# A change to a kernel

A Trainium2 kernel in raw Bass. Each change is traced through the code before it is run; then its result is given, and at the end why.

## The inputs

From the reference program:

~~~python
kernel_name = 'mk_seq_preln_d1_jaxref_r8_c82277'
_drawn_inputs = setup_inputs
def setup_inputs(seed: int=0):
    np.random.seed(seed)
    _w = jnp.asarray
    def _L0_attn_setup():
        import jax, jax.numpy as jnp
        import numpy as np
        D_ATT_IN = 128
        NUM_HEADS = 16
        D_Q = 64
        D_V = 64
        D_MODEL = 128
        def _trunc_normal(key, shape, std):
            return jax.random.truncated_normal(key, -3.0, 3.0, shape, dtype=jnp.float32) * std
        key = jax.random.key(seed)
        k_x, k_q, k_k, k_v, k_o = jax.random.split(key, 5)
        def init_w(k, out_f, in_f):
            s = np.sqrt(2.0 / (in_f + out_f))
            return _trunc_normal(k, (out_f, in_f), s)
        return {'in_features': jax.random.normal(k_x, (4, 256, D_ATT_IN), dtype=jnp.float32), 'w_q': init_w(k_q, NUM_HEADS * D_Q, D_ATT_IN), 'w_k': init_w(k_k, NUM_HEADS * D_Q, D_ATT_IN), 'w_v': init_w(k_v, NUM_HEADS * D_V, D_ATT_IN), 'w_o': init_w(k_o, D_MODEL, NUM_HEADS * D_V)}
    _L0_attn_in = _L0_attn_setup()
    def _L0_ffn_setup():
        import jax, jax.numpy as jnp
        import numpy as np
        E, K, D, H = (8, 2, 128, 256)
        B, S = (1, 128)
        def _grouped_swiglu(x_sorted, counts, w1, w2, w3):
            if hasattr(jax.lax, 'ragged_dot'):
                gs = counts.astype(jnp.int32)
                h = jax.nn.silu(jax.lax.ragged_dot(x_sorted, w1, gs)) * jax.lax.ragged_dot(x_sorted, w3, gs)
                return jax.lax.ragged_dot(h, w2, gs)
            pos = jnp.arange(x_sorted.shape[0])
            eid = jnp.searchsorted(jnp.cumsum(counts), pos, side='right')
            out = jnp.zeros((x_sorted.shape[0], w2.shape[-1]), x_sorted.dtype)
            for e in range(w1.shape[0]):
                xm = jnp.where((eid == e)[:, None], x_sorted, 0.0)
                he = jax.nn.silu(xm @ w1[e]) * (xm @ w3[e])
                out = out + he @ w2[e]
            return out
        key = jax.random.key(seed)
        k0, k1, k2, k3, k4 = jax.random.split(key, 5)
        sD = 1.0 / np.sqrt(D)
        sH = 1.0 / np.sqrt(H)
        return {'hidden_states': jax.random.normal(k0, (B, S, D), jnp.float32), 'gate_w': jax.random.normal(k1, (E, D), jnp.float32) * sD, 'w1': jax.random.normal(k2, (E, D, H), jnp.float32) * sD, 'w2': jax.random.normal(k3, (E, H, D), jnp.float32) * sH, 'w3': jax.random.normal(k4, (E, D, H), jnp.float32) * sD}
    _L0_ffn_in = _L0_ffn_setup()
    _d = {'L0_attn_in_features': _L0_attn_in['in_features'], 'L0_attn_w_q': _L0_attn_in['w_q'], 'L0_attn_w_k': _L0_attn_in['w_k'], 'L0_attn_w_v': _L0_attn_in['w_v'], 'L0_attn_w_o': _L0_attn_in['w_o'], 'L0_ffn_gate_w': _L0_ffn_in['gate_w'], 'L0_ffn_w1': _L0_ffn_in['w1'], 'L0_ffn_w2': _L0_ffn_in['w2'], 'L0_ffn_w3': _L0_ffn_in['w3']}
    _x0 = _d['L0_attn_in_features']
    _d['L0_attn_in_features'] = jax.random.normal(jax.random.fold_in(jax.random.key(seed), 1), (4, 1024, 128), dtype=_x0.dtype)
    del _x0
    return _d
def setup_inputs(seed=0):
    import zlib
    import numpy as np
    out = dict(_drawn_inputs(seed))
    spreads = {}
    factors = {}
    for name, (base, spread) in spreads.items():
        noise = np.random.default_rng([zlib.crc32(name.encode()), seed]).standard_normal(out[name].shape)
        drawn = base * np.exp(spread * noise) if base else spread * noise
        out[name] = jnp.asarray(drawn.astype(out[name].dtype))
    for name, factor in factors.items():
        out[name] = (out[name] * factor).astype(out[name].dtype)
    return out
~~~

## The kernel

This version passes the check below. Parts that the changes do not touch are left out, as marked.

~~~python
from contextlib import ExitStack
import numpy as np
import concourse.bass as bass
from concourse import mybir
P = 128
B, S, D = 4, 1024, 128
E, H, K = 8, 256, 2
F_ATT = 1024
EPS = 1e-5
N_TOK = B * S
QT = S // P
N_TILES = B * QT
HALF_QT = QT // 2
ORDER = list(range(HALF_QT))
for _b in range(B):
    for _i in range(HALF_QT):
        late = [_b * QT + HALF_QT + _i]
        early = [(_b + 1) * QT + _i] if _b + 1 < B else []
        ORDER += late + early if _b == 0 else early + late
assert sorted(ORDER) == list(range(N_TILES))
FC = F_ATT // P
GROUPS = [(a, 4) for a in range(0, N_TILES, 4)]
MOST = max(n for _, n in GROUPS)
NG = len(GROUPS)
ROWS_RING = 16
# ... lines 26 to 31 stand in the diff
OUT_LANES = 2 * LANES
MOST_TILES = (K * N_TOK + E * (P - 1)) // P
NT = -(-MOST_TILES // LANES) * LANES
SPARE = NT - K * N_TOK // P
HALF = 4
ROWS_HALF = K * P * sum(n for _, n in GROUPS[:HALF + 1])
NT0 = (ROWS_HALF - E * (P - 1)) // P // LANES * LANES
LISTS = [(0, NT0), (NT0, NT)]
NEAR = 16
FAR, LATER = 6, 64
LEVELS = (HALF, FAR, len(GROUPS) - 1)
SEG = len(LEVELS) * E
# ... lines 44 to 58 left out
FIN = 4
# ... lines 60 to 70 left out
    return [(a, FIN)] if apart == 2 and c < NF - 1 else [(a, 2), (a + apart, 2)]
assert all(sorted(ORDER[c * FIN:(c + 1) * FIN]) == [n + i for n, z in pieces(c) for i in range(z)] for c in range(NF))
XT_LEAD, TV_LEAD, S_LEAD = 3, 2, 1
STAT1_GROUP, STAT1_EARLY = 4, 12
# ... lines 75 to 81 stand in the diff
    ALU, ACT, AX = mybir.AluOpType, mybir.ActivationFunctionType, mybir.AxisListType
    ds = bass.ds
    xs = nc.dram_tensor("expert_rows", (XS_ROWS, ROW), f32, kind="Internal").ap()
    yb = nc.dram_tensor("choice_rows", (YB_ROWS, D), f32, kind="Internal").ap()
    ctx = ExitStack()
    with ctx:
        def sb(name, shape, dt=f32):
            return ctx.enter_context(nc.sbuf_tensor(name, shape, dt))
        def pb(name):
            return ctx.enter_context(nc.psum_tensor(name, [P, 512], f32))
        def sem(name):
            return ctx.enter_context(nc.semaphore(name))
        X = sb("X", [P, N_TILES, VG])
# ... lines 95 to 98 left out
        A_sb, M_sb = sb("A_sb", [P, P]), sb("M_sb", [P, VG + E])
# ... lines 100 to 102 left out
        identf, identb = sb("identf", [P, P]), sb("identb", [P, P], bf16)
        maskb = sb("maskb", [P, P], bf16)
        before = sb("before", [P, P], bf16)
# ... lines 106 to 112 stand in the diff
        TL = sb("TL", [P, N_TILES, P + VG])
        first = N_TILES * (P + VG) - 4 * F_ATT
        TLf = TL[:, :, :].rearrange("p t c -> p (t c)")
# ... lines 116 to 121 left out
        negmax, rowsum, rinv = (sb(n, [P, N_TILES]) for n in ("negmax", "rowsum", "rinv"))
# ... lines 123 to 126 left out
        rows = sb("rows", [P, ROWS_RING, K, ROW])
        top, topi = sb("top", [P, N_TILES, 8]), sb("topi", [P, N_TILES, 8], u32)
        dtop, dlog, elog = (sb(n, [P, N_TILES, 8]) for n in ("dtop", "dlog", "elog"))
        esum, einv = sb("esum", [P, N_TILES]), sb("einv", [P, N_TILES])
# ... lines 131 to 137 stand in the diff
        cnt, cnti, ntiles = sb("cnt", [1, NL, E]), sb("cnti", [1, NL, E], i32), sb("ntiles", [1, NL, E], i32)
        ntf, zeros = sb("ntf", [1, NL, E]), sb("zeros", [1, SEG])
        cum = sb("cum", [1, SEG + 1])
        taken = sb("taken", [1, E + 1])
        base = sb("base", [1, SEG + 1])
        new, jump, step = (sb(n, [1, SEG]) for n in ("new", "jump", "step"))
        pad0 = sb("pad0", [1, E], i32)
        iotat = sb("iotat", [1, NT])
# ... lines 146 to 157 left out
        pS = [ctx.enter_context(nc.psum_tensor(f"scores{i}", [P, 1024], f32)) for i in range(2)]
        pT, (pM, pO) = [pb("turned0"), pb("turned1")], [pb("mixed"), pb("weighed")]
        bank = [pS[0][:, 0:512], pS[0][:, 512:], pS[1][:, 0:512], pS[1][:, 512:], *pT, pM, pO]
        x_head, x_next, x_mid, x_tail, x_far = sem("x_head"), sem("x_next"), sem("x_mid"), sem("x_tail"), sem("x_far")
        wqk_lo_in, wqk_hi_in, wv_in, wo_in, gw_in, w_in = sem("wqk_lo_in"), sem("wqk_hi_in"), sem("wv_in"), sem("wo_in"), sem("gw_in"), sem("w_in")
        const0, ident_rdy, consts, pads_rdy = sem("const0"), sem("ident_rdy"), sem("consts"), sem("pads_rdy")
        A_mm, woT_mm, M_mm, gwT_mm = sem("A_mm"), sem("woT_mm"), sem("M_mm"), sem("gwT_mm")
        A_rdy, M_rdy, gwT_rdy = sem("A_rdy"), sem("M_rdy"), sem("gwT_rdy")
        gsum_rdy, gmean_rdy, gwc_rdy = sem("gsum_rdy"), sem("gmean_rdy"), sem("gwc_rdy")
        MT_mm, MT_rdy, MG_mm, MG_rdy = sem("MT_mm"), sem("MT_rdy"), sem("MG_mm"), sem("MG_rdy")
        xg_rdy = sem("xg_rdy")
        sd1_rdy, dtop_rdy = sem("sd1_rdy"), sem("dtop_rdy")
        woT_lo_rdy, woT_hi_rdy = sem("woT_lo_rdy"), sem("woT_hi_rdy")
        bn1_rdy, mv1_rdy, ve1_rdy, rstd1_rdy = sem("bn1_rdy"), sem("mv1_rdy"), sem("ve1_rdy"), sem("rstd1_rdy")
        bn2_rdy, mv2_rdy, ve2_rdy, rstd2_rdy = sem("bn2_rdy"), sem("mv2_rdy"), sem("ve2_rdy"), sem("rstd2_rdy")
        xn_rdy, xx_mm, xx_ev, tl_mm, tl_ev = sem("xn_rdy"), sem("xx_mm"), sem("xx_ev"), sem("tl_mm"), sem("tl_ev")
        s_mm, max_rdy, p_rdy = sem("s_mm"), sem("max_rdy"), sem("p_rdy")
# ... lines 175 to 181 stand in the diff
        listing, list_rdy, pad0_rdy, padded = sem("listing"), sem("list_rdy"), sem("pad0_rdy"), sem("padded")
        xt_in = [sem(f"xt_in{j}") for j in range(LANES)]
        y_out = [sem(f"y_out{q}") for q in range(OUT_LANES)]
        xT_mm, xT_rdy, h_mm, sil_rdy, g_rdy = sem("xT_mm"), sem("xT_rdy"), sem("h_mm"), sem("sil_rdy"), sem("g_rdy")
        ycol_rdy = sem("ycol_rdy")
        Wt_rdy, y_mm, y_rdy = sem("Wt_rdy"), sem("y_mm"), sem("y_rdy")
        y_zero, low_rdy, lowf_rdy, pick_rdy, sown_mm = (
            sem("y_zero"), sem("low_rdy"), sem("lowf_rdy"), sem("pick_rdy"), sem("sown_mm"))
        sum2 = sem("sum2")
        assert NF - N_EARLY == LAG
# ... lines 192 to 198 stand in the diff
        def blocks(u):
            return token_tile(u) % QT + 1
        def first_key(u):
            return token_tile(u) // QT * QT
        def chunks(u):
            return sum(-(-blocks(v) // 4) for v in range(u))
        def token_tile(u):
            return ORDER[u]
        def group_at(s, lag):
            return next((gr for gr, (a, n) in enumerate(GROUPS) if a + n - 1 + lag == s), None)
        def wait(eng, semaphore, count):
            if count > 0:
                eng.wait_ge(semaphore, count)
        def has_xx(s):
            return is_tile(s + XT_LEAD)
        def has_tl(s):
            return is_tile(s + TV_LEAD)
        def n_xx(s):
# ... lines 217 to 226 stand in the diff
        LAST = NF - 1
        FIRST_STORE = N_TILES + LAG + 1
        def turned(t):
            return range(min(2 * t + 2, t + LEAD), min(2 * t + 4, t + LEAD + 1, NT))
        yv = yb[0:K * N_TOK, :].rearrange("(k c p i) d -> p k c i d", k=K, c=NF, i=FIN)
# ... lines 232 to 238 stand in the diff
            xv = x.rearrange("b (i p) d -> p b i d", p=P)
            Xv = X[:, :, 0:D].rearrange("p (b i) d -> p b i d", b=B)
            sp.dma_start(wo_sb, w_o).then_inc(wo_in, 16)
            H2 = HALF_QT // 2
            sp.dma_start(Xv[:, 0, 0:HALF_QT, :], xv[:, 0, 0:HALF_QT, :]).then_inc(x_head, 16)
# ... lines 244 to 251 left out
            sp.dma_start(Xv[:, 1, HALF_QT:, :], xv[:, 1, HALF_QT:, :]).then_inc(x_tail, 16)
# ... lines 253 to 258 left out
            sp.wait_ge(pads_rdy, N_PADS)
# ... lines 260 to 320 left out
        def _(pool):
            nc.gpsimd.memset(identf[:, :], 0.0).then_inc(const0, 1)
            pool.wait_ge(const0, 1)
            nc.gpsimd.affine_select(out=identf[:, :], in_=identf[:, :], compare_op=ALU.not_equal, fill=1.0,
                                    base=0, pattern=[[-1, P]], channel_multiplier=1).then_inc(ident_rdy, 1)
# ... lines 326 to 334 left out
            def pad_constants():
                nc.gpsimd.memset(padrows[:, :, :], 0.0).then_inc(const0, 1)
                pool.wait_ge(const0, 2)
                nc.gpsimd.iota(padrows[:, :, COL_DEST].bitcast(u32), [[P, E + SPARE]], base=K * N_TOK,
                               channel_multiplier=1).then_inc(pads_rdy, 1)
            def mask_constants():
                nc.gpsimd.memset(maskb[:, :], 0.0).then_inc(const0, 1)
                nc.gpsimd.memset(onesb[:, :], 1.0).then_inc(consts, 1)
                pool.wait_ge(const0, 3)
                pool.wait_ge(consts, 2)
                nc.gpsimd.affine_select(out=maskb[:, :], in_=maskb[:, :], compare_op=ALU.is_ge, fill=MASK,
                                        base=0, pattern=[[-1, P]], channel_multiplier=1).then_inc(consts, 1)
                nc.gpsimd.tensor_copy(identb[:, :], identf[:, :]).then_inc(consts, 1)
                nc.gpsimd.affine_select(out=before[:, :], in_=onesb[:, :], compare_op=ALU.is_gt, fill=0.0,
                                        base=0, pattern=[[1, P]], channel_multiplier=-1).then_inc(consts, 1)
                nc.gpsimd.memset(seen[:, 0, :], 0.0).then_inc(consts, 1)
            def routing_constants():
                for k in range(K):
                    D_ = dests[:, :, k].bitcast(u32)
                    for c in (0, NF - 1):
                        n = CHUNKS[c][0]
                        nc.gpsimd.iota(D_[:, n:n + FIN], [[1, FIN]], base=k * N_TOK + c * FIN * P,
                                       channel_multiplier=FIN).then_inc(pads_rdy, 1)
                    for c in range(1, NF - 1, 2):
                        n = CHUNKS[c][0]
                        nc.gpsimd.iota(D_[:, n:n + 2 * FIN].rearrange("p (h c j) -> p h c j", h=2, c=2),
                                       [[2, 2], [FIN * P, 2], [1, 2]], base=k * N_TOK + c * FIN * P,
# ... lines 362 to 369 stand in the diff
                               allow_small_or_imprecise_dtypes=True).then_inc(pads_rdy, 1)
                nc.gpsimd.memset(zeros[:, :], 0.0).then_inc(pads_rdy, 1)
                nc.gpsimd.memset(cum[:, :], 0.0).then_inc(pads_rdy, 1)
                nc.gpsimd.memset(taken[:, :], 0.0).then_inc(pads_rdy, 1)
                nc.gpsimd.memset(base[:, :], 0.0).then_inc(pads_rdy, 1)
                nc.gpsimd.memset(wcol[:, 0:LIST0].bitcast(f32), 0.0).then_inc(pads_rdy, 1)
                nc.gpsimd.memset(rows[:, :, :, D:ROW], 0.0).then_inc(pads_rdy, 1)
            def scatter(gr, u, k):
                if (u, k) == (GROUPS[gr][0], 0):
                    pool.wait_ge(row_rdy, gr + 1)
                nc.gpsimd.indirect_dma_start(
                    xs, bass.IndirectOffsetOnAxis(ap=slots[:, u, k:k + 1], axis=0),
                    rows[:, u % ROWS_RING, k, :], None).then_inc(scattered[gr], 16)
            def store(r, q):
                pool.wait_ge(y_rdy, r * OUT_LANES + q + 1)
# ... lines 385 to 393 left out
            waiting = []
# ... lines 395 to 398 left out
            for u0 in range(STAT1_GROUP, STAT1_EARLY, STAT1_GROUP):
                rstd_1(u0)
            for s in range(LAST_SLOT + 1):
                u = s + STAT1_EARLY
                if is_tile(u) and u % STAT1_GROUP == STAT1_GROUP - 1:
                    rstd_1(u - STAT1_GROUP + 1)
                if waiting and is_tile(s):
                    pool.wait_ge(xx_ev, n_xx(s))
                    scatter(*waiting.pop(0))
                if is_tile(s - X1_LAG) and s <= N_TILES:
                    rstd_2(s - X1_LAG)
                if s == N_TILES:
                    rstd_2(N_TILES - 1)
                gr = group_at(s, PLACE_LAG)
                if gr is not None:
                    a, n = GROUPS[gr]
                    waiting += [(gr, v, k) for v in range(a, a + n) for k in range(K)]
                if waiting and is_tile(s):
                    pool.wait_ge(pt_ev, chunks(s + 1))
                    scatter(*waiting.pop(0))
                if waiting and is_tile(s + 1) and blocks(s) > 4:
                    pool.wait_ge(p_rdy, s + 2)
                    scatter(*waiting.pop(0))
                if waiting and s >= N_TILES:
                    pool.wait_ge(sil_rdy, s - N_TILES + 1)
                    scatter(*waiting.pop(0))
                if s == FIRST_STORE:
                    pool.wait_ge(y_zero, 16 * K)
                if s >= FIRST_STORE:
                    store(0, s - FIRST_STORE)
                elif waiting and s > N_TILES:
                    pool.wait_ge(g_rdy, s - N_TILES)
                    scatter(*waiting.pop(0))
            for t in range(LAST_SLOT + 1 - FIRST_STORE, NT0):
                store(t // OUT_LANES, t % OUT_LANES)
                if waiting:
                    pool.wait_ge(sil_rdy, t + LAG + 2)
                    scatter(*waiting.pop(0))
            with pool.Fori(NT0 // OUT_LANES, (NT - 1) // OUT_LANES) as r:
                for q in range(OUT_LANES):
                    store(r, q)
# ... lines 440 to 462 stand in the diff
                for c in range(0, w, 512):
                    n = min(512, w - c) // P
                    keys = XX[:, k0 + c // P:k0 + c // P + n, :]
# ... lines 466 to 478 stand in the diff
            def turn(u):
                pe.wait_ge(p_rdy, u + 1)
                for c in range(chunks(u + 1) - chunks(u)):
                    n = chunks(u) + c
                    wait(pe, pt_ev, n - 1)
                    for kt in range(4 * c, min(4 * c + 4, blocks(u))):
                        i = nc.tensor.transpose(pT[n % 2][:, kt % 4 * P:(kt % 4 + 1) * P],
                                                Pr[:, u % 2, kt * P:(kt + 1) * P], identf[:, :])
                    i.then_inc(pt_mm, 1)
# ... lines 488 to 500 stand in the diff
                mm(R_, before[:, :], chosen[:, a:a + n, :], start=False, stop=True).then_inc(rank_mm, 1)
            def weigh(u):
                pe.wait_ge(pt_ev, chunks(u + 1))
                if u < N_TILES - 1:
                    wait(pe, x1_rdy, u)
                for kt in range(blocks(u)):
                    i = mm(weighed(u), PT[:, u % 2, kt * P:(kt + 1) * P], TL[:, first_key(u) + kt, P:],
                           start=kt == 0, stop=kt == blocks(u) - 1)
                i.then_inc(pv_mm, 1)
            def clear():
                pe.wait_ge(xT_rdy, NT)
# ... lines 512 to 514 left out
            def sow(t):
                n = t - STORED
                pe.wait_ge(y_rdy, t + 1)
# ... lines 518 to 527 left out
            nc.tensor.transpose(pO[:, 0:E], gwc[:, :], identf[0:E, 0:E]).then_inc(gwT_mm, 1)
# ... lines 529 to 544 left out
            for c in range(FC):
                if c == FC // 2:
                    pe.wait_ge(M_rdy, 1)
                    pe.wait_ge(gwT_rdy, 1)
                    nc.tensor.transpose(pO[:, P:2 * P], M_sb[:, 0:P], identf[:, :]).then_inc(MT_mm, 1)
# ... lines 550 to 553 left out
            mm(pO[:, 0:E], MT, M_sb[:, VG:], start=True, stop=True).then_inc(MG_mm, 1)
# ... lines 555 to 557 left out
            pe.wait_ge(consts, N_CONST)
            def turn_x(m, j):
# ... lines 560 to 562 left out
                nc.tensor.transpose(bank[j % 2][:, 0:P], xt[:, j, 0:D], identf[:, :]).then_inc(xT_mm, 1)
            def up(m, j):
# ... lines 565 to 567 left out
                if isinstance(m, int) and t == RING - 1:
                    pe.wait_ge(x1_rdy, N_TILES)
                for c in range(2 * H // P):
                    i = mm(bank[2 + j % RING][:, c * P:(c + 1) * P], Wt[:, j % RING, c * P:(c + 1) * P],
                           xT[:, j % RING, :], start=True, stop=True)
                i.then_inc(h_mm, 1)
# ... lines 574 to 587 stand in the diff
                           start=c == 0, stop=c == H // P - 1)
                i.then_inc(y_mm, 1)
            def weights_of(m):
# ... lines 591 to 594 left out
            def step(m, j, w):
# ... lines 596 to 613 left out
                if m_is_0 and group_at(N_TILES + j, RANK_LAG) is not None:
                    ranks(group_at(N_TILES + j, RANK_LAG))
            for s in range(1 - XT_LEAD, N_TILES):
                if s > 1 - XT_LEAD and has_xx(s):
                    transposes(s)
                if is_tile(s + S_LEAD):
                    scores(s + S_LEAD)
                if has_tl(s):
# ... lines 622 to 631 stand in the diff
            turn_x(0, 1)
            weigh(N_TILES - 1)
# ... lines 634 to 640 stand in the diff
            with pe.Fori(2, M0) as m:
                w = weights_of(m)
                for j in range(LANES):
                    step(m, j, w)
            pe.wait_ge(list_rdy, 2)
            with pe.Fori(M0, M_TILES - 1) as m:
# ... lines 647 to 652 left out
            for t in range(NT - LAG, NT):
                sow(t - 2)
                j = t % LANES
                down(M_TILES - 1, j, w[LIST0 + j])
            sow(NT - 2)
            sow(NT - 1)
        @block.scalar
        def _(act):
            copy = nc.scalar.activation
# ... lines 662 to 668 stand in the diff
                copy(TL[:, token_tile(u), :], pM[:, 0:P + VG], ACT.Copy).then_inc(tl_ev, 1)
                act.wait_ge(sd1_rdy, u // STAT1_GROUP + 1)
                copy(X[:, token_tile(u), D:], pM[:, P + VG:P + VG + E], ACT.Copy, scale=sd1[:, u:u + 1]).then_inc(xg_rdy, 1)
            def out_pt(u):
                for c in range(chunks(u + 1) - chunks(u)):
                    n = chunks(u) + c
                    w = (min(4 * c + 4, blocks(u)) - 4 * c) * P
                    act.wait_ge(pt_mm, n + 1)
                    copy(PT[:, u % 2, 4 * c * P:4 * c * P + w], pT[n % 2][:, 0:w], ACT.Copy).then_inc(pt_ev, 1)
            def exps(u):
                w = blocks(u) * P
                act.wait_ge(max_rdy, u + 1)
                copy(Pr[:, u % 2, 0:w], pS[u % 2][:, 0:w], ACT.Exp, bias=negmax[:, u:u + 1], scale=1.0,
                     accum_out=rowsum[:, u:u + 1]).then_inc(p_rdy, 1)
# ... lines 683 to 687 left out
            def stage(m, j, w):
                copy(Wt[:, j % RING, :], W[:, ds(w * (SET // WIDE), SET)], ACT.Copy).then_inc(Wt_rdy, 1)
            def silu(m, j):
                act.wait_ge(h_mm, m * LANES + j + 1)
                copy(sil[:, j % RING, :], bank[2 + j % RING][:, 0:H], ACT.Silu).then_inc(sil_rdy, 1)
            def exp_logits(gr):
                a, n = GROUPS[gr]
                act.wait_ge(dlog_rdy, gr + 1)
                copy(elog[:, a:a + n, :], dlog[:, a:a + n, :], ACT.Exp).then_inc(elog_rdy, 1)
            for s in range(-XT_LEAD, LAST_SLOT + 1):
# ... lines 698 to 708 left out
                if s == -XT_LEAD:
                    act.wait_ge(woT_mm, FC)
                    copy(woT[:, FC // 2:, :].rearrange("p c q -> p (c q)"), pT[1][:, :],
                         ACT.Copy).then_inc(woT_hi_rdy, 1)
                    act.wait_ge(M_mm, 1)
                    copy(M_sb[:, 0:P], pS[1][:, 0:P], ACT.Copy).then_inc(M_rdy, 1)
                if has_xx(s):
                    out_xx(s)
                if s == -XT_LEAD:
                    act.wait_ge(MT_mm, 1)
                    copy(MT, pO[:, P:2 * P], ACT.Copy).then_inc(MT_rdy, 1)
                    act.wait_ge(A_mm, 1)
                    copy(A_sb[:, :], pS[0][:, 0:P], ACT.Copy, scale=float(F_ATT) ** -0.5).then_inc(A_rdy, 1)
                if has_tl(s):
                    out_tl(s)
                if is_tile(s):
                    out_pt(s)
                if is_tile(s + S_LEAD):
                    exps(s + S_LEAD)
                if group_at(s, PLACE_LAG) is not None:
                    exp_logits(group_at(s, PLACE_LAG))
            with act.Fori(1, M0 - 1) as m:
                w = weights_of(m, LANES)
                for j in range(LANES):
                    stage(m + (j + AHEAD) // LANES, (j + AHEAD) % LANES, w[j])
                    silu(m, j)
            act.wait_ge(list_rdy, 2)
            with act.Fori(M0 - 1, M_TILES - 1) as m:
# ... lines 737 to 745 left out
            for c in range(N_EARLY, N_LATER):
                act.wait_ge(sum1, c + 1)
                for n, z in pieces(c):
                    act.dma_start(ov[:, n:n + z, :], X[:, n:n + z, 0:D]).then_inc(out_done, 16)
            act.wait_ge(sum2, 2)
            n, z = pieces(LAST)[1]
            act.dma_start(ov[:, n:n + z, :], X[:, n:n + z, 0:D]).then_inc(out_done, 16)
        @block.vector
        def _(dve):
            v = nc.vector
            def stats1(u):
                v.bn_stats(bn1[:, u, :], X[:, token_tile(u), 0:D]).then_inc(bn1_rdy, 1)
# ... lines 758 to 760 left out
            def variance1(u0):
                t = slice(u0, u0 + STAT1_GROUP)
                dve.wait_ge(mv1_rdy, u0 + STAT1_GROUP)
                v.tensor_scalar(ve1[:, t], mv1[:, t, 1], EPS, None, ALU.add).then_inc(ve1_rdy, 1)
            def norm1(u):
                dve.wait_ge(rstd1_rdy, u // STAT1_GROUP + 1)
                wait(dve, xx_mm, n_xx(u - 4 - XT_LEAD) if u >= 4 else 0)
                v.tensor_scalar(xn[:, u % 4, :], X[:, token_tile(u), 0:D], mv1[:, u, 0:1], rstd1[:, u:u + 1],
                                ALU.subtract, ALU.mult).then_inc(xn_rdy, 1)
            def spread1(u0):
                t = slice(u0, u0 + STAT1_GROUP)
                dve.wait_ge(rstd1_rdy, u0 // STAT1_GROUP + 1)
                v.tensor_tensor(sd1[:, t], ve1[:, t], rstd1[:, t], ALU.mult).then_inc(sd1_rdy, 1)
            def maximum(u):
# ... lines 775 to 785 stand in the diff
                                       in1=X[:, token_tile(u), :], op0=ALU.mult, op1=ALU.add).then_inc(x1_rdy, 1)
            def stats2(u):
                dve.wait_ge(x1_rdy, u + 1)
                v.bn_stats(bn2[:, u, :], X[:, token_tile(u), 0:D]).then_inc(bn2_rdy, 1)
# ... lines 790 to 792 left out
            def variance2(u):
                dve.wait_ge(mv2_rdy, u + 1)
                v.tensor_scalar(ve2[:, u:u + 1], mv2[:, u, 1:2], EPS, None, ALU.add).then_inc(ve2_rdy, 1)
            def norm2(u):
                dve.wait_ge(rstd2_rdy, u + 1)
                gr = GROUPS_OF.get(u - ROWS_RING)
                if gr is not None and u - ROWS_RING == GROUPS[gr][0]:
                    dve.wait_ge(scattered[gr], 16 * K * GROUPS[gr][1])
                v.tensor_scalar(rows[:, u % ROWS_RING, :, 0:D],
                                X[:, token_tile(u):token_tile(u) + 1, 0:D].to_broadcast([P, K, D]),
                                mv2[:, u, 0:1], rstd2[:, u:u + 1], ALU.subtract, ALU.mult).then_inc(x2_rdy, 1)
            def top_values(u):
                dve.wait_ge(x1_rdy, u + 1)
                v.max(top[:, u, :], X[:, token_tile(u), D:]).then_inc(top_rdy, 1)
            def top_experts(u):
                dve.wait_ge(top_rdy, u + 1)
                v.max_index(topi[:, u, :], top[:, u, :], X[:, token_tile(u), D:]).then_inc(topi_rdy, 1)
            def route(gr):
# ... lines 811 to 819 left out
                v.tensor_tensor(chosen[:, t, :], hot[:, t, 0, :], hot[:, t, 1, :], ALU.add).then_inc(chosen_rdy, 1)
                dve.wait_ge(chosen_rdy, gr + 1)
                with nc.allow_low_precision("counts of at most 4"):
                    v.tensor_reduce(newc[:, gr, :], chosen[:, t, :].rearrange("p a e -> p e a"), AX.X,
                                    ALU.add).then_inc(newc_rdy, 1)
                dve.wait_ge(newc_rdy, gr + 1)
                v.tensor_tensor(seen[:, gr + 1, :], seen[:, gr, :], newc[:, gr, :], ALU.add).then_inc(seen_rdy, 1)
            def spread(gr):
                a, n = GROUPS[gr]
                t = slice(a, a + n)
                dve.wait_ge(rstd2_rdy, a + n)
                dve.wait_ge(dtop_rdy, gr + 1)
                v.tensor_tensor(dlog[:, t, :], dtop[:, t, :], rstd2[:, t].unsqueeze(2).to_broadcast([P, n, 8]),
                                ALU.mult).then_inc(dlog_rdy, 1)
            def places(gr):
# ... lines 835 to 862 stand in the diff
            n_link = [0]
            def link(i):
                n_link[0] += 1
                i.then_inc(listing, 1)
                dve.wait_ge(listing, n_link[0])
            def whole_tiles(l, above):
                link(v.tensor_scalar(cnti[:, 0:l + 1, :], cnt[:, 0:l + 1, :], float(above), None, ALU.add))
                link(v.tensor_scalar(ntiles[:, 0:l + 1, :], cnti[:, 0:l + 1, :], P.bit_length() - 1, None,
# ... lines 871 to 968 left out
            def tile_step(r, q):
                def of(q):
                    return r * (OUT_LANES // LANES) + q // LANES, q % LANES
                def place_of(q):
                    return r + q // OUT_LANES, q % OUT_LANES
                if isinstance(r, int):
                    for u in turned(r * OUT_LANES + q):
                        out_x(*divmod(u, OUT_LANES))
                else:
                    out_x(*place_of(q + LEAD))
                gated(*of(q))
                if not isinstance(r, int) or r * OUT_LANES + q >= LAG:
                    weighted(*place_of(q - LAG))
# ... lines 982 to 988 left out
            v.tensor_reduce(gsum[:, :], gw_sb[:, :], AX.X, ALU.add).then_inc(gsum_rdy, 1)
            dve.wait_ge(gsum_rdy, 1)
            v.tensor_scalar(gmean[:, :], gsum[:, :], 1.0 / D, None, ALU.mult).then_inc(gmean_rdy, 1)
# ... lines 992 to 994 left out
            v.tensor_copy(M_sb[:, VG:], pO[:, 0:E]).then_inc(gwT_rdy, 1)
# ... lines 996 to 1003 left out
            v.tensor_copy(M_sb[:, P:VG], pO[:, 0:E]).then_inc(MG_rdy, 1)
# ... lines 1005 to 1008 left out
            for s in range(-S_LEAD, N_TILES):
                u1, u2 = s + STAT1_EARLY, s - X1_LAG
                if s == ROUTE_LAG:
                    dve.wait_ge(pads_rdy, N_PADS)
                if s == 0:
# ... lines 1014 to 1021 stand in the diff
                    attend(u2)
                if u1 >= STAT1_EARLY and is_tile(u1):
                    aggregate1(u1)
                if is_tile(u2):
                    stats2(u2)
                if s >= 0 and is_tile(s + NORM1_LEAD):
# ... lines 1028 to 1030 left out
                if is_tile(u2):
                    aggregate2(u2)
                if is_tile(s + S_LEAD):
                    maximum(s + S_LEAD)
                if u1 >= STAT1_EARLY and is_tile(u1) and u1 % STAT1_GROUP == STAT1_GROUP - 1:
                    variance1(u1 - STAT1_GROUP + 1)
                if is_tile(u2):
                    variance2(u2)
                if is_tile(s - NORM2_LAG):
                    norm2(s - NORM2_LAG)
                if group_at(s, PLACE_LAG) is not None:
                    spread(group_at(s, PLACE_LAG))
                if is_tile(s - ROUTE_LAG):
                    top_values(s - ROUTE_LAG)
                if is_tile(s - ROUTE_LAG):
                    top_experts(s - ROUTE_LAG)
                if group_at(s, ROUTE_LAG) is not None:
                    route(group_at(s, ROUTE_LAG))
# ... lines 1049 to 1059 stand in the diff
                variance2(u)
            u, gr = N_TILES - 1, NG - 1
            end_of(u - 1)
            for j in range(2):
# ... lines 1064 to 1074 left out
            norm2(u - 1)
            tile_step(0, 1)
            norm2(u)
            spread(gr)
# ... lines 1079 to 1085 stand in the diff
                a, apart = CHUNKS[c]
                Xc = pairs[:, a // 2:a // 2 + apart // 2 + 1:apart // 2, :, :]
                if k == 0:
                    dve.wait_ge(yf_in[c % ZF], 16 * K * (c // ZF + 1))
                else:
                    dve.wait_ge(sum0, c + 1)
                v.tensor_tensor(Xc, Xc, yf[:, c % ZF, k, :, :].rearrange("p (n t) d -> p n t d", t=2),
                                ALU.add).then_inc([sum0, sum1][k], 1)
# ... lines 1094 to 1136 left out
~~~

## The check

Each version is built for the chip and then run in the instruction-level simulator with its race detector on. The run must end, and the outputs must be finite and agree with the reference within bounds. A version can fail by a data race, a semaphore race, a deadlock, NaN or inf, wrong values, a read of memory that it has not written, or a refusal by the build. The simulator fills memory that was never written with NaN and refuses most reads of bytes that still belong to an earlier tile. The race detector takes semaphore waits and drains, with what follows from them, as order. Queue order serves between TensorE's matmuls and transposes, except in the row-tile case below; on another engine it does not order a compute instruction's write after an earlier compute instruction's read, whatever the distance. It also counts as data races, when nothing orders them, two engines on one PSUM bank and 32-partition quadrant, reads included; two matmuls from different row tiles of one tiling mode into one bank and quadrant; and two Pool instructions in which different Q7 cores both read or both write the same 16 partitions, the cores being counted from each operand's start partition. A wait on an engine's compute instruction covers its earlier compute instructions. Most reads of SBUF or PSUM bytes last written under another tensor's name are refused, padding included.

## Change 1, to the kernel above

~~~diff
--- before.py
+++ after.py
@@ -26,6 +26,7 @@
 GROUPS_OF = {a + n: gr for gr, (a, n) in enumerate(GROUPS) for n in range(GROUPS[gr][1])}
 ROW = D + 4
 VG = D + E
+MIXED = P + VG + E
 COL_DEST, COL_W = D, D + 1
 STRETCH = N_TOK + P
 LANES = 8
@@ -75,7 +76,7 @@
 WARM, WARM_ON = 5, 8
 NORM1_LEAD = 4
 PV_LAG, X1_LAG, NORM2_LAG = 1, 2, 3
-ROUTE_LAG, RANK_LAG, PLACE_LAG = 2, 3, 3
+ROUTE_LAG, RANK_LAG, PLACE_LAG, WEIGH_LAG = 2, 3, 3, 4
 def build(nc, x, w_q, w_k, w_v, w_o, gate_w, w1, w2, w3, out):
     f32, bf16 = mybir.dt.float32, mybir.dt.bfloat16
     i32, u32 = mybir.dt.int32, mybir.dt.uint32
@@ -106,7 +107,7 @@
         onesb = sb("onesb", [P, P], bf16)
         halves = sb("halves", [P, STAT1_GROUP])
         iota8 = sb("iota8", [P, E])
-        stretch0 = sb("stretch0", [P, E])
+        stretch0, stretchb = sb("stretch0", [1, E]), sb("stretchb", [1, 1, E], bf16)
         dests = sb("dests", [P, N_TILES, K])
         xn = sb("xn", [P, 4, D])
         XX = sb("XX", [P, N_TILES, P])
@@ -131,7 +132,6 @@
         hot = sb("hot", [P, N_TILES, K, E], bf16)
         chosen = sb("chosen", [P, N_TILES, E], bf16)
         newc, seen = sb("newc", [P, NG, E], bf16), sb("seen", [P, NG + 1, E], bf16)
-        place = sb("place", [P, N_TILES, E])
         picked = sb("picked", [P, 2, MOST, K, E])
         slots = sb("slots", [P, N_TILES, K], u32)
         NL = len(LEVELS)
@@ -175,7 +175,7 @@
         pt_mm, pt_ev, pv_mm, rinv_rdy, x1_rdy = sem("pt_mm"), sem("pt_ev"), sem("pv_mm"), sem("rinv_rdy"), sem("x1_rdy")
         x2_rdy, top_rdy, topi_rdy = sem("x2_rdy"), sem("top_rdy"), sem("topi_rdy")
         dlog_rdy, elog_rdy, hot_rdy, chosen_rdy = sem("dlog_rdy"), sem("elog_rdy"), sem("hot_rdy"), sem("chosen_rdy")
-        newc_rdy, seen_rdy, rank_mm, place_rdy, picked_rdy = sem("newc_rdy"), sem("seen_rdy"), sem("rank_mm"), sem("place_rdy"), sem("picked_rdy")
+        newc_rdy, seen_rdy, rank_mm, place_rdy = sem("newc_rdy"), sem("seen_rdy"), sem("rank_mm"), sem("place_rdy")
         esum_rdy, einv_rdy, row_rdy = sem("esum_rdy"), sem("einv_rdy"), sem("row_rdy")
         scattered = [sem(f"scattered{gr}") for gr in range(NG)]
         held = sem("held")
@@ -192,7 +192,7 @@
         yf_in = [sem(f"yf_in{j}") for j in range(ZF)]
         sum0, sum1, out_done = sem("sum0"), sem("sum1"), sem("out_done")
         N_DESTS = 2 + (NF - 2) // 2
-        N_CONST, N_PADS, M_TILES = 6, 11 + K * N_DESTS, NT // LANES
+        N_CONST, N_PADS, M_TILES = 6, 12 + K * N_DESTS, NT // LANES
         ov = out.rearrange("b (i p) d -> p (b i) d", p=P)
         def is_tile(u):
             return 0 <= u < N_TILES
@@ -217,10 +217,9 @@
             return sum(has_xx(z) for z in range(-XT_LEAD, s + 1))
         def n_tl(s):
             return sum(has_tl(z) for z in range(-TV_LEAD, s + 1))
-        def xx_apart(s):
-            return s < N_TILES and (s < 0 or blocks(s) * P <= 512)
-        def xx_bank(s):
-            return pS[s % 2][:, 512:] if xx_apart(s) else pM[:, :]
+        def xx_home(s):
+            return pM[:, MIXED:MIXED + P] if s % 2 else pO[:, 2 * P:3 * P]
+        RANKS = pO[:, VG:VG + (MOST + 1) * E]
         LAST_SLOT = N_TILES - 1 + LANES
         assert PLACE_LAG <= LANES
         assert LATER == STORED and BY_PE == len(pick) and FIN * P == 512
@@ -232,7 +231,7 @@
         def weighed(u):
             return (pO if u < N_TILES - 1 else pT[1])[:, 0:VG]
         def product_bank(m, j):
-            return pO if isinstance(m, int) and m == 0 and j < 2 else bank[6 + j % 2]
+            return bank[6 + j % 2]
         block = ctx.enter_context(nc.Block())
         @block.sync
         def _(sp):
@@ -362,8 +361,9 @@
                                        channel_multiplier=FIN).then_inc(pads_rdy, 1)
                 nc.gpsimd.iota(iota8[:, :], [[1, E]], base=0, channel_multiplier=0,
                                allow_small_or_imprecise_dtypes=True).then_inc(pads_rdy, 1)
-                nc.gpsimd.iota(stretch0[:, :], [[STRETCH, E]], base=0, channel_multiplier=0,
-                               allow_small_or_imprecise_dtypes=True).then_inc(pads_rdy, 1)
+                for to in (stretch0[:, :], stretchb[:, 0, :]):
+                    nc.gpsimd.iota(to, [[STRETCH, E]], base=0, channel_multiplier=0,
+                                   allow_small_or_imprecise_dtypes=True).then_inc(pads_rdy, 1)
                 nc.gpsimd.iota(place_of_tok[:, :, :], [[1, FIN], [FIN, P]], base=LAST * FIN * P, channel_multiplier=0,
                                allow_small_or_imprecise_dtypes=True).then_inc(pads_rdy, 1)
                 nc.gpsimd.iota(iotat[:, :], [[1, NT]], base=0, channel_multiplier=0,
@@ -440,23 +440,11 @@
         @block.tensor
         def _(pe):
             mm = nc.tensor.matmul
-            def mixed_read(s):
-                if has_tl(s - 1):
-                    pe.wait_ge(xg_rdy, n_tl(s - 1))
-                else:
-                    wait(pe, xx_ev, n_xx(s - 1))
-                gr = group_at(s - 1, RANK_LAG)
-                if gr is not None:
-                    pe.wait_ge(place_rdy, gr + 1)
             def transposes(s):
-                if xx_apart(s):
-                    wait(pe, xx_ev, n_xx(s - 2))
-                else:
-                    mixed_read(s)
-                to = xx_bank(s)
+                wait(pe, xx_ev, n_xx(s - 2))
                 u = s + XT_LEAD
                 pe.wait_ge(xn_rdy, u + 1)
-                nc.tensor.transpose(to[:, 0:P], xn[:, u % 4, :], identf[:, :]).then_inc(xx_mm, 1)
+                nc.tensor.transpose(xx_home(s), xn[:, u % 4, :], identf[:, :]).then_inc(xx_mm, 1)
             def scores(u):
                 pe.wait_ge(tl_ev, n_tl(u - TV_LEAD))
                 k0, w = first_key(u), blocks(u) * P
@@ -466,13 +454,8 @@
                     mm(pS[u % 2][:, c:c + n * P], TL[:, token_tile(u), 0:P], keys, start=True, stop=c + 512 < w)
                 mm(pS[u % 2][:, w - P:w], identb[:, :], maskb[:, :], start=False, stop=True).then_inc(s_mm, 1)
             def projections(s):
-                if xx_apart(s):
-                    pe.wait_ge(xx_ev, n_xx(s))
-                    mixed_read(s)
-                else:
-                    pe.wait_ge(xx_ev, n_xx(s))
-                    if not has_xx(s):
-                        mixed_read(s)
+                pe.wait_ge(xx_ev, n_xx(s + TV_LEAD - XT_LEAD))
+                wait(pe, xg_rdy, n_tl(s - 1))
                 n = token_tile(s + TV_LEAD)
                 mm(pM[:, 0:P], A_sb[:, :], XX[:, n, :], start=True, stop=True)
                 mm(pM[:, P:P + VG + E], XX[:, n, :], M_sb[:, :], start=True, stop=True).then_inc(tl_mm, 1)
@@ -488,13 +471,16 @@
             def ranks(gr):
                 a, n = GROUPS[gr]
                 pe.wait_ge(chosen_rdy, gr + 1)
+                if gr == 0:
+                    pe.wait_ge(pads_rdy, N_PADS)
                 wait(pe, seen_rdy, gr)
-                pe.wait_ge(xg_rdy, n_tl(a + n - 1 + RANK_LAG))
-                R_ = pM[:, 0:n * E].rearrange("p (a e) -> p a e", a=n)
+                wait(pe, place_rdy, gr)
+                R_ = RANKS[:, 0:n * E].rearrange("p (a e) -> p a e", a=n)
                 if gr in LEVELS:
                     pe.wait_ge(seen_rdy, gr + 1)
-                    mm(pM[:, n * E:(n + 1) * E], onesb[:, :], seen[:, gr + 1, :], start=True, stop=True)
-                mm(R_, onesb[:, :], seen[:, gr:gr + 1, :].to_broadcast([P, n, E]), start=True, stop=False)
+                    mm(RANKS[:, n * E:(n + 1) * E], onesb[:, :], seen[:, gr + 1, :], start=True, stop=True)
+                mm(R_, onesb[0:1, :], stretchb[:, 0:1, :].to_broadcast([1, n, E]), start=True, stop=False)
+                mm(R_, onesb[:, :], seen[:, gr:gr + 1, :].to_broadcast([P, n, E]), start=False, stop=False)
                 for b in range(n - 1):
                     mm(R_[:, b + 1:, :], onesb[:, :], chosen[:, a + b:a + b + 1, :].to_broadcast([P, n - 1 - b, E]),
                        start=False, stop=False)
@@ -574,14 +560,10 @@
             def down(m, j, w):
                 t = m * LANES + j
                 pe.wait_ge(g_rdy, t + 1)
-                if not isinstance(m, int) or m > 0:
+                if not isinstance(m, int) or t >= 2:
                     pe.wait_ge(y_rdy, t - 1)
-                else:
-                    wait(pe, y_rdy, min(t, max(1, t - 1)))
-                    if t == 2:
-                        pe.wait_ge(place_rdy, NG)
-                    if t == 0:
-                        pe.wait_ge(x1_rdy, N_TILES)
+                elif t == 1:
+                    pe.wait_ge(x1_rdy, N_TILES - 1)
                 for c in range(H // P):
                     i = mm(product_bank(m, j)[:, 0:D], g[:, j % RING, c * P:(c + 1) * P],
                            w2_sb[:, ds(w + c * D, D)],
@@ -622,10 +604,10 @@
                     projections(s)
                 if is_tile(s):
                     turn(s)
+                if is_tile(s - PV_LAG):
+                    weigh(s - PV_LAG)
                 if group_at(s, RANK_LAG) is not None:
                     ranks(group_at(s, RANK_LAG))
-                if is_tile(s - PV_LAG):
-                    weigh(s - PV_LAG)
             pe.wait_ge(list_rdy, 1)
             w = weights_of(0)
             turn_x(0, 0)
@@ -634,7 +616,6 @@
             pe.wait_ge(w_in, 48)
             for j in range(LANES):
                 step(0, j, w)
-            pe.wait_ge(place_rdy, NG)
             w = weights_of(1)
             for j in range(LANES):
                 step(1, j, w)
@@ -662,7 +643,7 @@
             act.dma_start(gw_sb[:, :], gate_w).then_inc(gw_in, 16)
             def out_xx(s):
                 act.wait_ge(xx_mm, n_xx(s))
-                copy(XX[:, token_tile(s + XT_LEAD), :], xx_bank(s)[:, 0:P], ACT.Copy).then_inc(xx_ev, 1)
+                copy(XX[:, token_tile(s + XT_LEAD), :], xx_home(s), ACT.Copy).then_inc(xx_ev, 1)
             def out_tl(s):
                 u = s + TV_LEAD
                 act.wait_ge(tl_mm, n_tl(s))
@@ -775,11 +756,11 @@
                 dve.wait_ge(s_mm, u + 1)
                 v.tensor_reduce(negmax[:, u:u + 1], pS[u % 2][:, 0:blocks(u) * P], AX.X, ALU.max,
                                 negate=True).then_inc(max_rdy, 1)
-            def inverse(u):
-                dve.wait_ge(p_rdy, u + 1)
-                v.reciprocal(rinv[:, u:u + 1], rowsum[:, u:u + 1]).then_inc(rinv_rdy, 1)
+            def inverses(u):
+                dve.wait_ge(p_rdy, u + 2)
+                v.reciprocal(rinv[:, u:u + 2], rowsum[:, u:u + 2]).then_inc(rinv_rdy, 1)
             def attend(u):
-                dve.wait_ge(rinv_rdy, u + 1)
+                dve.wait_ge(rinv_rdy, u // 2 + 1)
                 dve.wait_ge(pv_mm, u + 1)
                 dve.wait_ge(xg_rdy, u + 1)
                 v.scalar_tensor_tensor(out=X[:, token_tile(u), :], in0=weighed(u), scalar=rinv[:, u:u + 1],
@@ -835,28 +816,29 @@
                 a, n = GROUPS[gr]
                 dve.wait_ge(rank_mm, gr + 1)
                 if gr in LEVELS:
-                    link(v.tensor_copy(cnt[:, LEVELS.index(gr), :], pM[0:1, n * E:(n + 1) * E]))
-                v.tensor_tensor(place[:, a:a + n, :], pM[:, 0:n * E].rearrange("p (a e) -> p a e", a=n),
-                                stretch0[:, :].unsqueeze(1).to_broadcast([P, n, E]), ALU.add).then_inc(place_rdy, 1)
+                    link(v.tensor_copy(cnt[:, LEVELS.index(gr), :], RANKS[0:1, n * E:(n + 1) * E]))
+                v.tensor_tensor(picked[:, gr % 2, 0:n, :, :], hot[:, a:a + n, :, :],
+                                RANKS[:, 0:n * E].rearrange("p (a e) -> p a e", a=n).unsqueeze(2).to_broadcast([P, n, K, E]),
+                                ALU.mult).then_inc(place_rdy, 1)
             def place_rows(gr):
                 a, n = GROUPS[gr]
                 t = slice(a, a + n)
                 r = slice(a % ROWS_RING, a % ROWS_RING + n)
-                dve.wait_ge(place_rdy, gr + 1)
-                v.tensor_tensor(picked[:, gr % 2, 0:n, :, :], hot[:, t, :, :],
-                                place[:, t, :].unsqueeze(2).to_broadcast([P, n, K, E]),
-                                ALU.mult).then_inc(picked_rdy, 1)
-                dve.wait_ge(elog_rdy, gr + 1)
-                v.tensor_reduce(esum[:, t], elog[:, t, :], AX.X, ALU.add).then_inc(esum_rdy, 1)
                 for h in range(2):
                     n0, n1 = token_tile(a + h), token_tile(a + h + 2)
                     v.tensor_copy(rows[:, r.start + h:r.stop:2, :, COL_DEST].bitcast(u32),
                                   dests[:, n0:n1 + 1:n1 - n0, :].bitcast(u32))
+                dve.wait_ge(place_rdy, gr + 1)
+                with nc.allow_low_precision("row numbers, exact in float32"):
+                    v.tensor_reduce(slots[:, t, :], picked[:, gr % 2, 0:n, :, :], AX.X, ALU.add)
+            def weigh_rows(gr):
+                a, n = GROUPS[gr]
+                t = slice(a, a + n)
+                r = slice(a % ROWS_RING, a % ROWS_RING + n)
+                dve.wait_ge(elog_rdy, gr + 1)
+                v.tensor_reduce(esum[:, t], elog[:, t, :], AX.X, ALU.add).then_inc(esum_rdy, 1)
                 dve.wait_ge(esum_rdy, gr + 1)
                 v.reciprocal(einv[:, t], esum[:, t]).then_inc(einv_rdy, 1)
-                dve.wait_ge(picked_rdy, gr + 1)
-                with nc.allow_low_precision("row numbers, exact in float32"):
-                    v.tensor_reduce(slots[:, t, :], picked[:, gr % 2, 0:n, :, :], AX.X, ALU.add)
                 dve.wait_ge(einv_rdy, gr + 1)
                 v.tensor_tensor(rows[:, r, :, COL_W], elog[:, t, 0:K], einv[:, t].unsqueeze(2).to_broadcast([P, n, K]),
                                 ALU.mult).then_inc(row_rdy, 1)
@@ -1014,8 +996,8 @@
                     dve.wait_ge(x_tail, 32)
                 if u1 < N_TILES and token_tile(u1) == (B - 1) * QT:
                     dve.wait_ge(x_far, 16)
-                if is_tile(u2):
-                    inverse(u2)
+                if is_tile(u2) and u2 % 2 == 0:
+                    inverses(u2)
                 if u1 >= STAT1_EARLY and is_tile(u1):
                     stats1(u1)
                 if is_tile(u2):
@@ -1049,11 +1031,14 @@
                 if group_at(s, PLACE_LAG) is not None:
                     places(group_at(s, PLACE_LAG))
                     place_rows(group_at(s, PLACE_LAG))
+                if group_at(s, WEIGH_LAG) is not None:
+                    weigh_rows(group_at(s, WEIGH_LAG))
                 part = s - (GROUPS[HALF][0] + GROUPS[HALF][1] - 1 + PLACE_LAG)
                 if 0 <= part < N_PARTS:
                     list_full(part)
             def end_of(u):
-                inverse(u)
+                if u % 2 == 0:
+                    inverses(u)
                 attend(u)
                 stats2(u)
                 aggregate2(u)
@@ -1079,7 +1064,9 @@
             tile_step(0, 2)
             places(gr)
             place_rows(gr)
-            for j in range(3, LANES):
+            tile_step(0, 3)
+            weigh_rows(gr)
+            for j in range(4, LANES):
                 tile_step(0, j)
             pairs = X[:, :, 0:D].rearrange("p (n t) d -> p n t d", t=2)
             def add_choice(c, k):
~~~

### Trace

1. Hunks in order.
- `MIXED = P + VG + E` = 272; `WEIGH_LAG` = 4.
- `stretch0` shrinks to [1, E]; new bf16 `stretchb` [1, 1, E]; `place` and `picked_rdy` go; `N_PADS` becomes 12 + K·N_DESTS.
- `xx_home(s)`: `pM[:, 272:400]` for odd s, `pO[:, 256:384]` for even s. `RANKS` = `pO[:, 136:176]`.
- `product_bank` is always `bank[6 + j % 2]`: pM for even j, pO for odd j.
- Pool: a second iota, into `stretchb`.
- PE: `mixed_read` removed; new waits in `transposes`, `projections`, `ranks`, `down`; a one-row matmul in `ranks`; `weigh` moves before `ranks`; `pe.wait_ge(place_rdy, NG)` removed.
- ACT: `out_xx` reads `xx_home(s)`.
- DVE: `inverses` in pairs; `places` writes `picked` from `RANKS`; `weigh_rows` split off `place_rows`.

2. Constants. One more iota increments `pads_rdy`, matching 11 → 12. The largest stretch is 7·4224 = 29568. Each value is e·33·128, and e·33 ≤ 231 fits 8 significant bits, so bf16 holds it exactly. `ranks(0)` waits `pads_rdy >= N_PADS` before reading `stretchb`, which covers that iota. Columns in pM: projections 0:272, transposes 272:400. Columns in pO: weigh 0:136, ranks 136:176, transposes 256:384. No bytes overlap, and all lie inside 512. The banks are now shared by three engines, though. The Trainium skill, "PSUM — Partial Sum Buffer", states that two engines on one bank and quadrant collide even at disjoint columns and even when both only read. All these operands span 128 partitions.

3. Slot order. With XT_LEAD 3, TV_LEAD 2 and S_LEAD 1:
- PE slot s: `transposes(s)`, `scores(s+1)`, `projections(s)`, `turn(s)`, `weigh(s-1)`, `ranks`.
- ACT slot s: `out_xx(s)`, `out_tl(s)`, `out_pt(s)`, `exps(s+1)`.
- DVE slot s: `attend(s-2)`, then `maximum(s+1)`.
- `n_xx(s)` = s + 4 and `n_tl(s)` = s + 3 while tiles remain.

4. pO, even slot. Is `transposes(s)`, a PE write to pO, ordered after `attend(s-2)`, a DVE read of `weighed(u)` = `pO[:, 0:136]`? Take s = 2.
- `weigh(0)` ends PE slot 1 and raises `pv_mm` to 1.
- `attend(0)` waits `rinv_rdy >= 1`, `pv_mm >= 1` and `xg_rdy >= 1`, then reads pO. `rinv_rdy` 1 needs `p_rdy >= 2`, from `exps(1)` in ACT slot 0, so it is met early.
- The next PE instruction after `weigh(0)` is `transposes(2)`. No `ranks` intervenes, since the first has 0 + 4 − 1 + 3 = 6.
- Its waits are `wait(pe, xx_ev, n_xx(0))` = 4 and `pe.wait_ge(xn_rdy, 6)`.
- `xx_ev` 4 comes from `out_xx(0)` in ACT slot 0, long before `attend(0)`.
- `xn_rdy` 6 is the sixth `norm1`, u = 5. The DVE loop has `if s >= 0 and is_tile(s + NORM1_LEAD)`, with NORM1_LEAD 4. Its body is left out; the condition places tile 5 in DVE slot 1, one slot before `attend(0)`.
- `turn(1)` earlier waited `p_rdy >= 2`, which follows `maximum(1)` in DVE slot 0, also too early.

So nothing the PE has waited on follows `attend(0)`. In the other direction, `attend(0)` waits on `rinv_rdy` 1, met early, on `pv_mm` 1, which is raised before the transpose, and on `xg_rdy` 1 from `out_tl(-2)`. The preceding DVE instructions of slot 2, `inverses(0)` and `stats1(14)`, wait on nothing from PE slot 2. The write to `pO[:, 256:384]` and the read of `pO[:, 0:136]` are both released by `weigh(0)`, on one bank in all four quadrants, and are unordered.

5. The ACT read of the same bank. `out_xx(2)` waits `xx_mm >= n_xx(2)` = 6 and reads `pO[:, 256:384]`. Its predecessor `exps(2)` waited `max_rdy >= 3`, from `maximum(2)` in DVE slot 1, before `attend(0)`. The ACT read is therefore also unordered against `attend(0)`, a second pair on pO. The pattern repeats at s = 4, 6, … 28, the last slot with `has_xx` (28 + 3 = 31). At s = 16, for instance, `xn_rdy >= 20` comes from DVE slot 15, while `attend(14)` runs in slot 16.

6. pO at s = 0 and −2. No `attend` exists yet. `weigh(0)` in slot 1 waits `pt_ev >= chunks(1)`, from `out_pt(0)`, which follows `out_xx(0)` on ACT; a wait covers earlier instructions, so that pair closes. The setup uses of pO before s = −2 are partly in left-out lines.

7. pM, odd slot. Is `transposes(s)` ordered after `out_tl(s-1)`, which reads pM? Take s = −1.
- It waits `xx_ev >= n_xx(-3)` = 1 and `xn_rdy >= 3`. The old `xg_rdy` wait left with `mixed_read`.
- `projections(-2)` waited `xx_ev >= n_xx(-3)` and raised `tl_mm` to 1.
- `out_tl(-2)` then reads `pM[:, 0:264]` and `pM[:, 264:272]`.
- `scores(0)`, with its `tl_ev` wait, comes after the transpose in the slot.

The PE write to `pM[:, 272:400]` is thus unordered against `out_tl(-2)`, unless the prologue `norm1` calls in left-out lines wait on ACT that late. The printed `xx_mm` wait in `norm1` is zero for u < 4. At s = 1 the waits are `xx_ev` 3, from `out_xx(-1)`, and `xn_rdy` 5, from DVE slot 0, and `out_tl(0)` stays uncovered.

8. `projections(s)` against `out_xx(s)`, odd s. The wait dropped to `n_xx(s - 1)`; `xg_rdy >= n_tl(s-1)` covers ACT slot s − 1 up to `out_tl`. At s = −1, `scores(0)` waits `tl_ev >= n_tl(-2)` = 1, also from slot −2. `out_xx(-1)` reads `pM[:, 272:400]` while `projections(-1)` writes `pM[:, 0:272]`, with no wait between them: another bank conflict, in every odd slot to 27.

9. `ranks`. At s = 6 it follows `weigh(5)` directly and writes `RANKS` in pO, while `attend(5)` waits on PE only through `pv_mm >= 6`. `places(0)` waits `rank_mm >= 1` in DVE slot 6, before `attend(5)` in slot 7, and that wait orders the matmuls first. The one-row matmul reads from partition 0, as the others do; the Trainium skill does not say how the builder tiles it. The accumulation itself holds: the first `R_` matmul has `start=True`, and the later ones add on columns it wrote.

10. `inverses(u)`, u even: `p_rdy >= u + 2` covers `rowsum[u:u+2]`; `attend(u)` waits u // 2 + 1. For u = 30, `end_of(30)` needs `p_rdy` 32, from `exps(31)` in ACT slot 30. The count reaches 16, which `attend(31)` needs, so no wait here is unmet.

11. `weigh_rows(gr)` increments `row_rdy` after `place_rows(gr)` in DVE order, so the wait in `scatter` covers `slots` and the `COL_DEST` copies. Group 6 runs at s = 27 + 4 = 31, inside the loop; group 7 runs in the tail. All eight increments occur. The changed `down` waits come far later than the conflicts above.

12. Weighing. No operand is shown illegal, SBUF use shrinks, and no wait cycle appears before slot 2. The earliest conflicts are on pM at s = −1 (steps 7 and 8); the one in step 8 rests on printed waits. The pO conflicts of steps 4 and 5 follow at s = 2 and recur each even slot. They are missing orderings, present on every schedule, so the race detector should stop the run on a PSUM bank conflict early in the attention loop.

Verdict before the run: it fails with a data race (chance of passing: 3 in 100).

### Result

The version failed with a data race.

~~~text
PsumBankConflict: PSUM bank conflict (core 0): DVE READ(weighed) and the earlier PE WRITE(weighed) both use PSUM bank 7, partitions 0-31, and nothing orders them: the earlier instruction is PE instruction #42 and engine DVE is only synchronized with PE instructions through #41.
Prior Instruction I-1405 :  PE Matmult wait:S[xn_rdy]>=2 out=[dt.float32@weighed_set+256:[[512, 128], [1, 128]]] in=[dt.float32@identf_set:[[128, 128], [1, 128]], dt.float32@xn_set+128:[[512, 128], [1, 128]]] start_tensor_calc=True stop_tensor_calc=True is_transpose=True tile_size=(128, 128) tile_position=(0, 0)  update:S[xx_mm]++1
Current Instruction I-4304 : DVE TensorCopy wait:S[MG_mm]>=1 out=[dt.float32@M_sb_set+128:[[144, 128], [1, 8]]] in=[dt.float32@weighed_set:[[512, 128], [1, 8]]]  update:S[MG_rdy]++1
~~~

## Trying a fix

The message names `transposes(-2)`, waiting `xn_rdy >= 2`, which writes columns 256:384 of `weighed` (pO, bank 7), and the DVE copy of `pO[:, 0:E]` that raises `MG_rdy`. `MG_mm >= 1` synchronizes DVE only through PE instruction 41; the transpose is 42. Its other wait, `n_xx(-4)`, is zero. The even arm of `xx_home` set this off: its columns are disjoint, its bank is not. Later even slots clash with `attend`, and odd slots in pM with `out_tl` and `projections`. A repair must keep transposes away from DVE's bank and order PE against ACT in pM. The spare score halves serve before slot 0; pM serves after, with two waits, so the loop needs no scores bank. `RANKS` also shares pO with product 1: `down` waits neither on `places` of the last group nor on anything after it; likely a clash if LAG exceeds 1.

~~~diff
--- before.py
+++ after.py
@@ -219,5 +219,5 @@
             return sum(has_tl(z) for z in range(-TV_LEAD, s + 1))
         def xx_home(s):
-            return pM[:, MIXED:MIXED + P] if s % 2 else pO[:, 2 * P:3 * P]
+            return pS[s % 2][:, 512:512 + P] if s < 0 else pM[:, MIXED:MIXED + P]
         RANKS = pO[:, VG:VG + (MOST + 1) * E]
         LAST_SLOT = N_TILES - 1 + LANES
@@ -443,4 +443,6 @@
             def transposes(s):
                 wait(pe, xx_ev, n_xx(s - 2))
+                if s >= 0:
+                    pe.wait_ge(xg_rdy, n_tl(s - 1))
                 u = s + XT_LEAD
                 pe.wait_ge(xn_rdy, u + 1)
@@ -455,5 +457,5 @@
                 mm(pS[u % 2][:, w - P:w], identb[:, :], maskb[:, :], start=False, stop=True).then_inc(s_mm, 1)
             def projections(s):
-                pe.wait_ge(xx_ev, n_xx(s + TV_LEAD - XT_LEAD))
+                pe.wait_ge(xx_ev, n_xx(s))
                 wait(pe, xg_rdy, n_tl(s - 1))
                 n = token_tile(s + TV_LEAD)
@@ -565,4 +567,6 @@
                 elif t == 1:
                     pe.wait_ge(x1_rdy, N_TILES - 1)
+                    if LAG > 1:
+                        pe.wait_ge(place_rdy, NG)
                 for c in range(H // P):
                     i = mm(product_bank(m, j)[:, 0:D], g[:, j % RING, c * P:(c + 1) * P],
~~~

From slot 0, pM is written by PE and read only by ACT until the products; `xg_rdy` orders the next transpose after `out_tl`, and `xx_ev` orders projections after `out_xx`. pO keeps `weigh` and `ranks`, ordered by `x1_rdy` and `rank_mm`. The negative slots regain their passing homes. The new risks are a wait cycle at `down(1)` if the left-out `step` lags otherwise than its tail suggests, the one-row matmul, and faults in left-out lines. Passing looks likelier than not. Chance of passing: 77 in 100.

The patched version passed the check.

The run confirms that the reported pair and any clash behind it are gone; the patched version was not run on a chip. The patch cures the fault but gives up the even-slot home in pO: from slot 0 each transpose waits for the preceding `out_tl`. Before slot 0, `n_xx(s)` in `projections` orders more than pM needs. The sentence before the patch that a repair must keep transposes away from DVE's bank is too strict: a transpose may share pO if waits order it, and the ACT read of it, against every access there by another engine. The `LAG > 1` hunk rests on a guess at left-out lines, and no run tested it alone.

## Why change 1 failed

The rule comes from the Trainium skill, "PSUM — Partial Sum Buffer": two engines on one bank and quadrant collide even at disjoint columns. The setup copy also stands in the passing kernel, where `xx_apart(-2)` sent this transpose to `pS[0][:, 512:]`, another bank.

By the same page, an overlap on a chip raises `PSUM_COLLISION` (status 1004) and mostly corrupts the read, here gate columns of `M_sb` (not run).

The trace in hindsight. The right edit, `xx_home` placing transposes in pO, was blamed, but through a later pair than the reported one. Steps 2, 4, 5, 7 and 8 decided the forecast. Step 6 left the real pair open as "partly in left-out lines", although the `MG_mm` matmul and the `MG_rdy` copy were printed; only the call of `transposes(-2)` and the copy's waits were not. Step 12 is false in "The earliest conflicts are on pM at s = −1" and "early in the attention loop": the first is on pO at s = −2, in the setup. Steps 4 and 7 rested partly on left-out `norm1` calls. Step 7's "The old `xg_rdy` wait left with `mixed_read`" does not hold at s = −1: `xx_apart(-1)` sent the old transpose to `pS[1][:, 512:]` without that wait, and the wait in `projections` stays as `wait(pe, xg_rdy, n_tl(s - 1))`. No run reported the conflicts of steps 4, 5, 7 and 8 separately; the patched version removes them through its homes and waits. Step 11 set the new `down` waits aside as late without tracing `RANKS` against product 1, which now share pO.

To carry over. When a PSUM output moves into free columns of a bank already in use, list every access to that bank in the same quadrants, setup code and the writing engine's own included, and see that the moved write and each of its reads is ordered against every one of them by another engine. Test the first trip, where a count such as `n_xx(s - 2)` is zero and the wait vanishes.
